# A change to a kernel

A Trainium2 kernel in raw Bass. Each change is traced through the code before it is run; then its result is given, and at the end why.

## The inputs

The reference program's inputs, by name, type and shape:

~~~text
x: float32 [6250, 32]
src: int32 [100000]
dst: int32 [100000]
edge_attr3_2x32: float32 [100000, 2, 32]
edge_attr_2: float32 [100000, 2]
edge_attr_3: float32 [100000, 3]
L0_gnn_W1a: float32 [32, 64]
L0_gnn_b1a: float32 [64]
L0_gnn_W2a: float32 [64, 64]
L0_gnn_b2a: float32 [64]
L0_gnn_W1b: float32 [64, 64]
L0_gnn_b1b: float32 [64]
L0_gnn_W2b: float32 [64, 32]
L0_gnn_b2b: float32 [32]
L1_gnn_W1: float32 [32, 32]
L1_gnn_b1: float32 [32]
L1_gnn_W2s: float32 [32, 64]
L1_gnn_b2s: float32 [64]
L1_gnn_W2d: float32 [32, 64]
L1_gnn_b2d: float32 [64]
L1_gnn_attn: float32 [1, 2, 32]
L2_gnn_weight: float32 [4, 4, 32, 32]
L3_gnn_stn1_w: float32 [125, 1, 64]
L3_gnn_stn1_b: float32 [64]
L3_gnn_stn2_w: float32 [125, 64, 64]
L3_gnn_stn2_b: float32 [64]
L3_gnn_stn3_w: float32 [64, 64]
L3_gnn_stn3_b: float32 [64]
L3_gnn_stn4_w: float32 [64, 3]
L3_gnn_stn4_b: float32 [3]
L3_gnn_conv_w: float32 [125, 32, 32]
L3_gnn_conv_b: float32 [32]
~~~

## The kernel

This version passes the check below. Parts that the changes do not touch are left out, as marked.

~~~python
from contextlib import ExitStack, contextmanager
import concourse.bass as bass
import concourse.mybir as mybir
import numpy as np
F32 = mybir.dt.float32
BF16 = mybir.dt.bfloat16
I32 = mybir.dt.int32
ALU = mybir.AluOpType
ACT = mybir.ActivationFunctionType
AX = mybir.AxisListType
N, E = 6250, 100000
D_IN, D_HID, HEADS = 32, 64, 2
K3 = 125
P = 128
NE = 784
PARTS = ((0, 80, 782), (80, 48, 780))
# ... lines 17 to 19 left out
KEYS = NB + 1
# ... lines 21 to 36 left out
class Phase:
    def __init__(self, nc):
        self.nc, self.made = nc, []
# ... lines 40 to 43 left out
    def sems(self, *names):
        return [self.sem(n) for n in names]
@contextmanager
def phase(nc):
    ph = Phase(nc)
    with ExitStack() as ctx:
        ph.ctx = ctx
        yield ph
    nc.clear_and_free_semaphores(ph.made)
    nc.all_engine_barrier()
class Chain:
    def __init__(self, eng, sem):
        self.eng, self.sem, self.n = eng, sem, 0
    def after(self, ins):
        ins.then_inc(self.sem, 1)
        self.n += 1
        self.eng.wait_ge(self.sem, self.n)
# ... lines 61 to 64 left out
    def until(self, n):
        self.eng.wait_ge(self.sem, n)
    def again(self):
        self.eng.sem_clear(self.sem)
        self.n = 0
class Landings:
    HALF = T // 2
    def __init__(self, ph, name, buffers):
        self.of = [ph.sems(f"{name}{b}a", f"{name}{b}b") for b in range(buffers)]
        self.seen = ph.sem("paced")
# ... lines 75 to 81 left out
    def wait(self, eng, b, groups):
        eng.wait_ge(self.of[b][0], groups * (16 * self.HALF))
        eng.sem_inc(self.seen, 1)
        eng.wait_ge(self.of[b][1], groups * (16 * self.HALF))
class Spare:
    WIDTH = 192
    def __init__(self, k, ph):
        self.of = sb(k, ph, "spare", [LO, T, self.WIDTH])
        self.cleared, self.seen = ph.sems("cleared", "spared")
# ... lines 91 to 100 left out
def sb(k, ph, name, shape, dt=F32):
    ctx = ph.ctx if ph is not None else k.ctx
    return ctx.enter_context(k.nc.sbuf_tensor(f"{name}_{k.nc.next_id()}", shape, dt))
def pb(k, ph, name, shape, dt=F32):
# ... lines 105 to 119 left out
def edge_loads(eng, to, of, width, sem):
    for first, count, each, edge in edge_parts():
        flat = of[edge * width:(edge + count * each) * width].rearrange("(p f) -> p f", p=count)
        eng.dma_start(to[first:first + count, 0:each * width], flat).then_inc(sem, 16)
# ... lines 124 to 138 left out
    return eng.snap(k.registers[eng.engine][t], min_val=0, max_val=NB - 1)
# ... lines 140 to 147 left out
class PsumColumns:
    def __init__(self, k, ph, rows=None):
        self.k = k
        self.rows = sb(k, ph, "rows", [LO, T, LO], BF16) if rows is None else rows
        self.of = pb(k, ph, "column16", [LO, LO, T], BF16)
        self.rowed, self.columned = ph.sems("rowed", "columned")
# ... lines 154 to 166 left out
def constants_phase(k, weights, x):
# ... lines 168 to 178 left out
    with phase(nc) as ph:
# ... lines 180 to 183 left out
        made, own, cleared, loaded = ph.sems("made", "own", "cleared", "loaded")
        with nc.Block() as block:
            @block.gpsimd
            def _(pool):
                nc.gpsimd.iota(col_i[:], pattern=[[1, LO]], base=0, channel_multiplier=0).then_inc(made, 1)
                nc.gpsimd.iota(lane_i[:], pattern=[[1, 1]], base=0, channel_multiplier=1).then_inc(made, 1)
                nc.gpsimd.iota(diff_i[:], pattern=[[1, LO]], base=0, channel_multiplier=-1).then_inc(made, 1)
# ... lines 191 to 205 left out
            def _(dve):
# ... lines 207 to 210 left out
                dve.wait_ge(made, 3)
# ... lines 212 to 222 left out
class TableWeights:
    WIDE, SLIM, TENT = K3 * D_HID, K3 * D_IN, 16 * D_IN
    def __init__(self, k, stn2_w, conv_w, tent_w):
        self.of = stn2_w, conv_w, tent_w
# ... lines 227 to 233 left out
    def load(self, eng, sem):
        stn2_w, conv_w, tent_w = self.of
        for n in range(2):
            to = self.raw_wide[n * D_HID:(n + 1) * D_HID, :]
            eng.dma_start(to.rearrange("p (k o) -> p k o", k=K3), stn2_w.rearrange("k i o -> i k o")).then_inc(sem, 16)
# ... lines 239 to 247 left out
    def parts(self, k, ph):
        self.thirds = sb(k, ph, "thirds", [LO, self.step * SPLIT_STEPS], BF16)
    STEPS = 4
# ... lines 251 to 260 left out
    def store_wide(self, eng, sem):
        eng.dma_start(self.wide, self.raw_wide[:]).then_inc(sem, 16)
    def store_slim(self, eng, sem):
        eng.dma_start(self.slim, self.thirds[:, 0:self.SLIM + self.TENT]).then_inc(sem, 16)
    STORES = 16 * 2
class Sorter:
# ... lines 267 to 273 left out
    def one_hots(self, k, dve, g, b, column=None):
        column = k.column[:, 0:KEYS] if column is None else column
        at = self.key[:, bass.ds(g * T, T), :].rearrange("p t a -> p (t a)")
        return dve.tensor_tensor(self.one[b][:].rearrange("p t (a h) -> p (t a) h", a=2),
                                 mid(column, 2 * T), last(at, KEYS), ALU.is_equal)
FILL = 26
FILLS = SLOTS // (LO * FILL)
def fill_rows(eng, rows, tile, sem, n, count=1):
    parts = rows.rearrange("(n p t) f -> n p (t f)", p=LO, t=FILL)[bass.ds(n, count)].rearrange("n p f -> p n f")
    of = tile[:].rearrange("p t f -> p (t f)")
    eng.dma_start(parts, mid(of, count)).then_inc(sem, 16)
def load_phase(k, s, src, dst, uv, uvw, s_rows):
    nc = k.nc
    with phase(nc) as ph:
# ... lines 288 to 293 left out
        loaded, own, drawn, filled, hot, counted, cleared, weighed = ph.sems(
# ... lines 295 to 354 left out
def starts_phase(k, s, lists):
    nc = k.nc
    rows = G
    with phase(nc) as ph:
# ... lines 359 to 364 left out
        numbered, own, ready, stored, loaded, cleared = ph.sems(
            "numbered", "own", "ready", "stored", "loaded", "cleared")
        with nc.Block() as block:
# ... lines 368 to 371 left out
            def _(dve):
# ... lines 373 to 380 left out
                for n in range(2):
                    at = slice(n * KEYS, (n + 1) * KEYS)
# ... lines 383 to 397 left out
            def _(sp):
                sp.wait_ge(ready, 1)
                for n in range(2):
                    sp.dma_start(lists[n].rearrange("(p t) -> p t", t=T), found_i[:, n, :]).then_inc(stored, 16)
                sp.wait_ge(stored, 32)
# ... lines 403 to 406 left out
def place_phase(k, s, carried, s_rows, d_rows):
    nc = k.nc
    pairs = NE // T // 2
    with phase(nc) as ph:
# ... lines 411 to 419 left out
        hot, ranked, own, placed, headed, seen, fetched, drawn, filled, split, stored = ph.sems(
            "hot", "ranked", "own", "placed", "headed", "seen", "fetched", "drawn", "filled", "split", "stored")
        brought = ph.sems("brought0", "brought1")
        scattered = Landings(ph, "scattered", 2)
        def at(x, b):
            return x[b][0:P, :, 0:4 * 2 * KEYS].rearrange("p c (t h) -> p c t h", t=4)
        spare = Spare(k, ph)
        with nc.Block() as block:
            @block.vector
            def _(dve):
# ... lines 430 to 435 left out
                with dve.Fori(0, pairs) as i:
                    c.again()
                    for b in range(2):
# ... lines 439 to 446 left out
                        c.after(dve.tensor_tensor(at(rank_p, b), at(rank_p, b), s.one[b][:].rearrange("p (c t) h -> p c t h", c=2), ALU.mult))
                        c.after(dve.tensor_reduce(slot[:].rearrange("p (c t) a -> p c (t a)", c=2),
                                                  at(rank_p, b).rearrange("p c t (a h) -> p c (t a) h", a=2), AX.X, ALU.add))
# ... lines 450 to 459 left out
            def _(pe):
                with pe.Fori(0, pairs) as i:
                    for b in range(2):
# ... lines 463 to 465 left out
                        def upon(half, first, count):
                            at = rank_p[b][0:P, half, (first - 4 * half) * 2 * KEYS:(first - 4 * half + count) * 2 * KEYS]
                            return at.rearrange("p (t h) -> p t h", t=count)
# ... lines 469 to 479 left out
            def _(act):
                def heads(i, b):
                    scattered.wait(act, b, i)
                    at8 = bass.ds((i * 2 + b) * T, T)
                    nc.scalar.copy(row_now[b][:, :, 0:7], s.head[:, at8, :]).then_inc(headed, 1)
                    nc.scalar.copy(row_now[b][:].bitcast(I32)[:, :, SRC:DST + 1], s.key_i[:, at8, :]).then_inc(headed, 1)
# ... lines 486 to 495 left out
            def _(sp):
# ... lines 497 to 508 left out
                k.table_w.store_wide(sp, stored)
# ... lines 510 to 514 left out
                k.table_w.store_slim(sp, stored)
                sp.wait_ge(stored, TableWeights.STORES)
# ... lines 517 to 540 left out
class Spline:
    WIDTH = 4 * 3 + 2 * 3 + 2 * 2 + 2
    def __init__(self, k, ph, count=T, room=None):
# ... lines 544 to 552 left out
    def cell(self, dve, c, at):
        frac, rest = self.side[:, :, 1, :], self.side[:, :, 0, :]
        c.after(dve.tensor_scalar(frac, at, 4.0, None, ALU.mult))
# ... lines 556 to 562 left out
        for scale, of, more in ((10.0, node, whole[:, :, 0]), (5.0, flat, whole[:, :, 1]), (3.0, flat, self.upper[:])):
# ... lines 564 to 608 left out
def turn_phase(k, s_rows, d_rows, h16, sums):
    nc = k.nc
    with phase(nc) as ph:
# ... lines 612 to 624 left out
        hot, based, own, turned, copied, widened, picked, joined, summed, ready, seen = ph.sems(
# ... lines 626 to 631 left out
        with nc.Block() as block:
# ... lines 633 to 707 left out
            def _(act):
                with act.Fori(0, QUADS) as i:
                    for b in range(4):
                        g = i * 4 + b
                        act.wait_ge(turned, g + 1)
                        nc.scalar.copy(turned_s[:], turned_p[:]).then_inc(copied, 1)
                        nc.scalar.copy(hot_s[b % 2][:], hot16[b % 2][:].rearrange("p l t -> p t l")).then_inc(widened, 1)
                        act.wait_ge(loaded[b], i * 16 + 16)
                        act.sem_inc(seen, 1)
                        nc.scalar.copy(k.head_s[:, tiles(g), NODE], row[b][:].bitcast(I32)[:, :, DST])
                        nc.scalar.copy(k.head_s[:, tiles(g), UV:SRC], row[b][:, :, UV:SRC])
                        act.wait_ge(picked, g + 1)
                        nc.scalar.copy(row[b][:].bitcast(BF16)[:, :, 2 * S_W:], feat_p[:, :, 0:3 * D_IN]).then_inc(joined, 1)
# ... lines 721 to 739 left out
def first_sum_phase(k, d_rows, dest):
    nc = k.nc
    with phase(nc) as ph:
# ... lines 743 to 748 left out
        hot, kept, summed, ready, seen, own = ph.sems("hot", "kept", "summed", "ready", "seen", "own")
        loaded = [ph.sem(f"loaded{b}") for b in range(4)]
        with nc.Block() as block:
# ... lines 752 to 775 left out
            def _(act):
                act.sem_inc(kept, 8)
                with act.Fori(0, QUADS) as i:
                    for b in range(4):
# ... lines 780 to 782 left out
                        nc.scalar.copy(k.lo_d[:, to], row[b][:, :, DLO]).then_inc(kept, 1)
                        nc.scalar.copy(k.src_d[:, to], row[b][:].bitcast(I32)[:, :, SRC]).then_inc(kept, 1)
# ... lines 785 to 800 left out
class Layer:
    def __init__(self, weights, biases, C, end=None):
        self.weights, self.biases, self.C, self.end = weights, biases, C, end
    def hold(self, k, ph, K, blocks, onwards):
        self.K, self.blocks, self.onwards, self.ways = K, blocks, onwards, blocks // onwards
        self.weight = sb(k, ph, "weight", [blocks * K, self.ways, onwards * self.C])
        across_nodes = self.end is not None
        self.bias = sb(k, ph, "bias", [onwards * self.C, 1] if across_nodes else [LO, self.C]) if self.biases else None
        self.loads = blocks * len(self.weights) + len(self.biases) * (onwards if across_nodes else 1)
    def clear(self, dve):
        return dve.memset(self.weight[:], 0.0)
    def load(self, eng, sem):
        for n in range(self.blocks):
            col = n % self.onwards * self.C
            for of in self.weights:
                to = self.weight[n * self.K:(n + 1) * self.K, n // self.onwards, col:col + of.shape[1]]
                eng.dma_start(to, of).then_inc(sem, 16)
                col += of.shape[1]
        col = 0
        for of in self.biases:
            width = of.shape[0]
            if self.end is None:
                eng.dma_start(self.bias[:, col:col + width], across(of)).then_inc(sem, 16)
            else:
                for n in range(self.onwards):
                    to = self.bias[n * self.C + col:n * self.C + col + width]
                    eng.dma_start(to, of.rearrange("(c a) -> c a", a=1), allow_slow_non_contiguous=True).then_inc(sem, 16)
            col += width
def dense_phase(k, src, K, layers, finish, behind=None, shelf=None):
    nc = k.nc
    S = len(layers) - 1
# ... lines 832 to 843 left out
    with phase(nc) as ph:
# ... lines 845 to 852 left out
        turned, back, taken, own, cleared, weighed, ready = ph.sems("turned", "back", "taken", "own", "cleared", "weighed", "ready")
        shelved, stored, storing = ph.sems("shelved", "stored", "storing")
        copied = [ph.sem(f"copied{s}") for s in range(S + 1)]
        made = [ph.sem(f"made{s}") for s in range(S)]
# ... lines 857 to 862 left out
        with nc.Block() as block:
            @block.sync
            def _(sp):
# ... lines 866 to 868 left out
                if shelf is not None:
                    table, of = shelf
                    rows = table.rearrange("(j p) f -> p j f", p=LO)
                    for n, (first, count) in enumerate(chunks):
                        sp.wait_ge(shelved, n + 1)
                        sp.sem_inc(storing, 1)
                        sp.dma_start(rows[:, first:first + count, :], of[:, first:first + count, :]).then_inc(stored, 16)
                    sp.wait_ge(stored, 16 * len(chunks))
            @block.tensor
            def _(pe):
                for step in range(len(chunks) + lags[-1]):
                    for s in range(S + 1, -1, -1):
# ... lines 881 to 885 left out
                        if s == 0:
                            if n >= 2:
                                pe.wait_ge(copied[0], n - 1)
                            for q, blocks in stacks(0, count):
                                of = src[:, first + q:first + q + blocks, :]
                                of = of.rearrange("p j f -> p (j f)") if blocks > 1 else src[:, first + q, :]
                                at = q // packs[0] * LO
                                m = nc.tensor.transpose(in_p[b][0:blocks * K, at:at + LO], of, k.ident[:])
# ... lines 894 to 902 left out
                        if s <= S:
# ... lines 904 to 909 left out
                            m.then_inc(made[s - 1], 1)
                        else:
                            if n >= 2:
                                pe.wait_ge(taken, n - 1)
                            for q, blocks in stacks(S, count):
                                at = q // packs[S] * LO
                                m = nc.tensor.matmul(out_p[b][:, q:q + blocks, :].rearrange("p j f -> p (j f)"),
                                                     of[0:blocks * layer.K, at:at + LO], layer.weight[0:blocks * layer.K, 0, 0:blocks * C_out],
# ... lines 918 to 920 left out
            def _(act):
                for step in range(len(chunks) + lags[-2] + 1):
                    for s in range(S, -1, -1):
# ... lines 924 to 928 left out
                        if s == 0:
                            act.wait_ge(turned, n + 1)
                            if n >= 2:
                                act.wait_ge(made[0] if S else back, n - 1)
                            nc.scalar.copy(stage[0][b][0:rows, 0:cols], in_p[b][0:rows, 0:cols]).then_inc(copied[0], 1)
# ... lines 934 to 937 left out
                        else:
# ... lines 939 to 941 left out
                            act.wait_ge(made[s - 1], n + 1)
                            if n >= 2:
                                act.wait_ge(made[s] if s < S else back, n - 1)
# ... lines 945 to 947 left out
            def _(dve):
# ... lines 949 to 952 left out
                def raised(s, n):
# ... lines 954 to 959 left out
                    dve.wait_ge(made[s - 1], n + 1)
                    if n >= 2:
                        dve.wait_ge(made[s] if s < S else back, n - 1)
# ... lines 963 to 995 left out
def copy_to(dest):
    def finish(dve, c, made, bias, first, count):
        to = dest[:, first:first + count, :]
        return dve.tensor_copy(to, made) if bias is None else dve.tensor_tensor(to, made, bias, ALU.add)
# ... lines 1000 to 1011 left out
def over_zero_to(dest):
    def finish(dve, c, made, bias, first, count):
        to = dest[:, first:first + count, :]
        c.after(dve.tensor_tensor(to, made, bias, ALU.add))
        return dve.tensor_scalar(to, to, 0.0, None, ALU.max)
    return finish
def add_to(dest):
    def finish(dve, c, made, bias, first, count):
        to = dest[:, first:first + count, :]
        c.after(dve.tensor_tensor(to, to, bias, ALU.add))
        return dve.tensor_tensor(to, to, made, ALU.add)
# ... lines 1023 to 1031 left out
def add_phase(k, dest, other):
    def body(dve, c, ph):
        dve.tensor_tensor(dest[:], dest[:], other[:], ALU.add)
    dve_phase(k, body)
def norm_phase(k, x, dest):
    nc = k.nc
    with phase(nc) as ph:
        mean, var, root = (sb(k, ph, n, [LO, NB]) for n in ("mean", "var", "root"))
        cent, sq = sb(k, ph, "cent", [LO, NB, D_IN]), sb(k, ph, "sq", [LO, NB, D_IN])
        own, ready, rooted = ph.sems("own", "ready", "rooted")
# ... lines 1042 to 1059 left out
def elu_phase(k, v, C, bias=None, degree=None):
    nc = k.nc
    with phase(nc) as ph:
        low, d = sb(k, ph, "low", [LO, NB, C]), sb(k, ph, "d", [LO, NB])
        own, ready, exped = ph.sems("own", "ready", "exped")
# ... lines 1065 to 1084 left out
class Table:
    STEPS = 4
    def __init__(self, k, ph, src, K, weights, C, rows, side, wide, piece, table, tail=None, shared=False, banks=5, zs=2):
        self.k, self.src, self.K, self.C, self.rows, self.side = k, src, K, C, rows, side
# ... lines 1089 to 1094 left out
        self.parts = len(self.counts)
        self.pieces = -(-self.parts // piece)
# ... lines 1097 to 1099 left out
        self.takers = [s % 2 if shared else 0 for s in range(2 * self.parts)]
# ... lines 1101 to 1111 left out
        self.taken, self.seen, self.flipped, self.copied, self.made, self.weighed = ph.sems(
            "taken", "seen", "flipped", "copied", "made", "weighed")
        self.ready, self.waited, self.asked = ph.sems("ready", "waited", "asked")
        self.out = ph.sems("out_scalar", "out_vector")
        self.stored = [ph.sem(f"stored{z}") for z in range(zs)]
# ... lines 1117 to 1119 left out
        for to, of in zip(self.weights, self.weights_of):
            sp.dma_start(to[:], of).then_inc(self.weighed, 16)
        sp.wait_ge(self.weighed, 16 * len(self.weights))
    def parts_of(self, h):
        return range(h * self.piece, min(self.parts, (h + 1) * self.piece))
    def rows_of(self, h):
        return sum(self.counts[q] for q in self.parts_of(h))
    def store(self, sp, g, b, i):
        cells, unit = self.cells, self.unit
        to = self.flat[:, bass.ds(g, 1), :].rearrange("p a (c r u) -> p (a c) r u", c=cells, r=self.rows)
        for h in range(self.pieces):
            nth, upto = b * self.pieces + h, b * self.parts + self.parts_of(h)[-1] + 1
            for e in sorted(set(self.takers)):
                sp.wait_ge(self.out[e], (i + 1) * self.of_pair(e) + self.of_pair(e, upto))
                sp.sem_inc(self.asked, 1)
            first, rows = self.starts[self.parts_of(h)[0]], self.rows_of(h)
            of = self.z[nth % self.zs][:, 0:rows * cells * unit].rearrange("p (c r u) -> p c r u", c=cells, r=rows)
            sp.dma_start(to[:, :, first:first + rows, :].rearrange("p c r u -> p c (r u)"),
                         of.rearrange("p c r u -> p c (r u)")).then_inc(self.stored[nth % self.zs], 16)
# ... lines 1139 to 1145 left out
        to, rest = self.now[b], self.rest[b][:]
# ... lines 1147 to 1154 left out
    def begin_copies(self, act):
        act.sem_inc(self.out[0], self.of_pair(0))
        act.wait_ge(self.flipped, 1)
        self.k.nc.scalar.copy(self.turned[0][:], self.turned_p[:, 0:len(self.stacks), :]).then_inc(self.copied, 1)
    def take(self, eng, copy, taker, g, b, i):
        C, side, unit, cells, wide = self.C, self.side, self.unit, self.cells, self.wide * self.C
        for h in range(self.pieces):
            nth = b * self.pieces + h
            mine = [q for q in self.parts_of(h) if self.takers[b * self.parts + q] == taker]
            if not mine:
                continue
            z, first, rows = self.z[nth % self.zs], self.starts[self.parts_of(h)[0]], self.rows_of(h)
            eng.wait_ge(self.stored[nth % self.zs], (i * (2 * self.pieces // self.zs) + nth // self.zs) * 16)
            eng.sem_inc(self.seen if taker == 0 else self.waited, 1)
            if self.tail is not None:
                to = window(z[:], wide, [(unit, cells * rows), (1, unit - wide)])
                copy(to, self.tail[:, bass.ds(g, 1), :].broadcast_to([LO, cells * rows, unit - wide]))
            for q in mine:
                r, n = self.starts[q] - first, self.counts[q]
                eng.wait_ge(self.made, g * self.parts + (q + 1))
                to = window(z[:], r * unit, [(rows * unit, cells), (unit, n), (1, wide)])
                of = window(self.made_p[(b * self.parts + q) % self.banks][:], 0, [(self.step * C, cells), (side * C, n), (1, wide)])
                copy(to, of).then_inc(self.out[taker], 1)
    def scalar(self, act, g, b, i, more=True):
        nc = self.k.nc
        if more:
            act.wait_ge(self.flipped, g + 2)
            nc.scalar.copy(self.turned[1 - b][:], self.turned_p[:, 0:len(self.stacks), :]).then_inc(self.copied, 1)
        self.take(act, nc.scalar.copy, 0, g, b, i)
# ... lines 1184 to 1192 left out
    def multiply(self, pe, g, b, i, parts):
        nc, banks, one, pair = self.k.nc, self.banks, self.side * self.C, 2 * self.parts
        if parts[0] == 0:
            pe.wait_ge(self.copied, g + 1)
            pe.sem_inc(self.ready, 1)
        for q in parts:
            s = b * self.parts + q
            had = s - banks if s >= banks else max(n for n in range(pair) if n % banks == s % banks)
            e = self.takers[had]
            pe.wait_ge(self.out[e], (i + 1 if s >= banks else i) * self.of_pair(e) + self.of_pair(e, had + 1))
            w, at = self.counts[q] * one, self.starts[q] * one
            for n, (stack, weight, rows) in enumerate(self.terms):
                m = nc.tensor.matmul(self.made_p[s % banks][:, 0:w], self.turned[b][0:rows, stack, :],
                                     weight[0:rows, at:at + w], start=n == 0, stop=n == len(self.terms) - 1)
            m.then_inc(self.made, 1)
    def finish(self, eng):
        whole = NB // 2 * (2 * self.pieces // self.zs)
        for z in range(self.zs):
            eng.wait_ge(self.stored[z], 16 * (whole + sum(n % self.zs == z for n in range(self.pieces))))
def table_phase(k, *args, **kw):
    with phase(k.nc) as ph:
# ... lines 1214 to 1217 left out
        with k.nc.Block() as block_:
# ... lines 1219 to 1223 left out
            def _(dve):
# ... lines 1225 to 1229 left out
                with dve.Fori(0, NB // 2 - 1) as i:
                    c.again()
                    for b in range(2):
                        dve.wait_ge(table.flipped, i * 2 + (b + 1))
                        table.three(dve, c, block(i * 2 + (b + 2)), b)
                        if shared:
                            table.take(dve, dve.tensor_copy, 1, i * 2 + b, b, i)
                dve.wait_ge(table.flipped, NB - 2)
                table.three(dve, c, table.src[:, NB - 1, :], 0)
                if shared:
                    for g in range(NB - 3, NB):
                        table.take(dve, dve.tensor_copy, 1, g, g % 2, g // 2)
# ... lines 1242 to 1248 left out
            @block_.tensor
            def _(pe):
                table.flip(pe, 0, 0)
                pe.wait_ge(table.weighed, 16 * len(table.weights))
                with pe.Fori(0, NB // 2) as i:
                    for b in range(2):
                        g = i * 2 + b
                        table.flip(pe, g + 1, 1 - b)
                        table.multiply(pe, g, b, i, range(table.parts))
                table.multiply(pe, NB - 1, 0, NB // 2, range(table.parts))
class PairTable:
# ... lines 1260 to 1266 stand in the diff
        self.unit, self.col = wide * C, 5 * C
        self.flat = table.rearrange("(j p c) f -> p j (c f)", j=NB, p=LO)
        self.weights_of = weights
        self.weights = sb(k, ph, "weights", [LO, self.PARTS * self.col])
        self.now = sb(k, ph, "now", [LO, 2, self.K])
        self.turned = sb(k, ph, "turned", [LO, LO])
        self.z = [sb(k, ph, "z", [LO, self.PIECE * self.cells * self.unit]) for _ in range(self.ZS)]
        self.turned_p = pb(k, ph, "turned_p", [LO, LO])
# ... lines 1275 to 1281 stand in the diff
    def pieces(self, blocks):
        return [(h, j) for h in range(self.PARTS // self.PIECE) for j in range(blocks)]
    def uses(self, z):
        return sum((2 * h + j) % self.ZS == z for h, j in self.pieces(2))
    def at(self, q, j, blocks):
        return q * blocks + j
    def store(self, sp, i, blocks=2):
# ... lines 1289 to 1295 stand in the diff
                         self.z[z][:].rearrange("p (c x) -> p c x", c=cells)).then_inc(self.stored[z], 16)
    def sync(self, sp):
        sp.dma_start(self.weights[:], self.weights_of).then_inc(self.weighed, 16)
        sp.wait_ge(self.weighed, 16)
        with sp.Fori(0, self.PAIRS) as i:
            self.store(sp, i)
        self.store(sp, self.PAIRS, 1)
        for z in range(self.ZS):
            last_one = sum((2 * h) % self.ZS == z for h in range(self.PARTS // self.PIECE))
            sp.wait_ge(self.stored[z], 16 * (self.PAIRS * self.uses(z) + last_one))
    def pair(self, dve, i):
# ... lines 1307 to 1311 left out
    def single_ahead(self, dve):
        dve.wait_ge(self.flipped, self.PAIRS)
        dve.sem_inc(self.seen, 1)
        dve.tensor_copy(self.now[:, 0, :], self.src[:, NB - 1, :]).then_inc(self.taken, 1)
    def flip(self, pe, i):
        pe.wait_ge(self.taken, i + 1)
        pe.sem_inc(self.ready, 1)
        pe.wait_ge(self.copied, i)
        of = self.now[:].rearrange("p a k -> p (a k)")
        self.k.nc.tensor.transpose(self.turned_p[:], of, self.k.ident[:]).then_inc(self.flipped, 1)
    def multiply(self, pe, i, parts, blocks=2):
        nc, K = self.k.nc, self.K
        if parts[0] == 0:
            pe.wait_ge(self.copied, i + 1)
            pe.sem_inc(self.ready, 1)
# ... lines 1327 to 1334 stand in the diff
    def turned_copy(self, act, i, blocks=2):
        act.wait_ge(self.flipped, i + 1)
        act.wait_ge(self.made, i * self.STEPS)
# ... lines 1338 to 1366 stand in the diff
        self.K, self.C = K, C
        self.table = dram(k, "corners", [NN * self.CELLS * 25 * self.WIDE, C])
    def making_pairs(self, h, weights):
        return h, weights, self.C, self.WIDE, self.table
    def making(self, h, weights):
        return h, self.K, weights, self.C, 25, 5, self.WIDE, 5 if self.C == D_HID else 3, self.table
AHEAD = 3
class Indices:
    def __init__(self, k, ph, of, buffers=4):
        self.of, self.ahead = of, buffers - 1
        self.now = [sb(k, ph, "now", [LO, T], I32) for _ in range(buffers)]
        self.ready, self.seen = ph.sem("indexed"), ph.sem("seen")
# ... lines 1379 to 1385 left out
        to, H = self.now[b][:, n * T // 2:(n + 1) * T // 2], T // 2
# ... lines 1387 to 1391 left out
def gather(pool, to, table, indices, i, b, gathered, half=None, spare=None):
# ... lines 1393 to 1402 left out
def second_sum_phase(k, table, dest, making):
    nc = k.nc
    with phase(nc) as ph:
# ... lines 1406 to 1409 left out
        hot, summed, own, seen, filed = ph.sems("hot", "summed", "own", "seen", "filed")
        gathered = Landings(ph, "gathered", 4)
        indices = Indices(k, ph, k.src_d)
        other = PairTable(k, ph, *making)
        spare = Spare(k, ph)
        with nc.Block() as block:
            @block.gpsimd
            def _(pool):
                spare.begin(pool)
                with pool.Fori(0, QUADS) as i:
                    for b in range(4):
                        pool.wait_ge(indices.ready, i * 4 + (b + 1))
                        pool.sem_inc(seen, 1)
                        gather(pool, got, table, indices, i, b, gathered, spare=spare)
            @block.vector
            def _(dve):
                c = Chain(dve, own)
# ... lines 1427 to 1433 stand in the diff
                    load_blocks(k, dve, k.of_dst, g - 1)
                    now = blocks_of(k, dve)
                    dve.wait_ge(summed, g + 1)
                    for t in range(T):
                        to = at_block(dest, now[t])
                        c.after(dve.tensor_tensor(to, to, sum_p[1 - b2][:, t, :], ALU.add))
                    indices.put(dve, g + 3, (b + 3) % 4)
                with dve.Fori(0, other.PAIRS - 1) as i:
                    c.again()
                    for b in range(4):
# ... lines 1444 to 1454 stand in the diff
                    to = at_block(dest, block_of(k, dve, t))
                    c.after(dve.tensor_tensor(to, to, sum_p[(G - 1) % 2][:, t, :], ALU.add))
            def sums(pe, i, b):
                g, b2 = i * 4 + b, b % 2
                pe.wait_ge(hot, g + 1)
                gathered.wait(pe, b, i + 1)
                for t in range(T):
                    for n in range(3):
                        m = nc.tensor.matmul(sum_p[b2][:, t, :], hot_d[b2][:, :, t], got[b][:, t, n * D_HID:(n + 1) * D_HID],
                                             start=n == 0, stop=n == 2)
                m.then_inc(summed, 1)
            @block.sync
            def _(sp):
                other.sync(sp)
            @block.tensor
            def _(pe):
                nc.tensor.matmul(sum_p[1][:].rearrange("p t f -> p (t f)"), k.zero16[:], zeros(k),
                                 start=True, stop=True).then_inc(summed, 1)
                other.flip(pe, 0)
                pe.wait_ge(other.weighed, 16)
                quarters = (0, 7, 13, 19, other.PARTS)
                with pe.Fori(0, other.PAIRS) as i:
                    for b in range(4):
                        other.multiply(pe, i, range(quarters[b], quarters[b + 1]))
                        if b == 3:
                            other.flip(pe, i + 1)
                        sums(pe, i, b)
                other.multiply(pe, other.PAIRS, range(other.PARTS), 1)
                for i in range(other.PAIRS, QUADS):
# ... lines 1484 to 1486 left out
            def _(act):
                act.dma_start(k.lod_by_lane.rearrange("(g p t) -> p g t", p=LO, t=T),
                              k.lo_d[:, 0:G * T].rearrange("p (g t) -> p g t", t=T)).then_inc(filed, 16)
                other.scalar(act)
                act.wait_ge(filed, 16)
def tent_phase(k, table, t16, dest):
    nc = k.nc
    W = 2 * D_IN + 4
    RING, NINE = 8, 9
    with phase(nc) as ph:
# ... lines 1497 to 1508 left out
        hot, based, crossed, widened, picked, taken, summed, own, stepped, seen = ph.sems(
# ... lines 1510 to 1518 left out
        rows = k.lo_rows.rearrange("(g x) -> g x", g=G)
# ... lines 1520 to 1524 left out
        with nc.Block() as block:
# ... lines 1526 to 1591 left out
            def _(act):
                def cross(g, quad, b8):
# ... lines 1594 to 1599 left out
                    steps.after(m)
                    nc.scalar.activation(to, to, ACT.Relu, bias=1.0, scale=-1.0).then_inc(crossed, 1)
                def group_of(g, b8):
                    act.wait_ge(hot, g + 1)
                    nc.scalar.copy(hot_s[b8 % 4][:], hot16[b8 % 4][:].rearrange("p l t -> p t l")).then_inc(widened, 1)
                steps = Chain(act, stepped)
# ... lines 1606 to 1608 left out
                with act.Fori(0, LAPS) as i:
                    steps.again()
# ... lines 1611 to 1616 left out
            def _(pe):
                def pick(quad, n):
                    pe.wait_ge(crossed, quad * 4 + 8)
                    pe.wait_ge(taken, quad + 1)
                    for b in range(4):
                        load_blocks(k, pe, k.of_src, quad * 4 + b)
                        now = blocks_of(k, pe)
                        for t in range(T):
                            at = (b * T + t) * NINE
                            m = nc.tensor.matmul(here_p[n][:, at:at + NINE], crossed_s[n * 4 + b][:, :, t],
# ... lines 1627 to 1652 left out
class Corners:
# ... lines 1654 to 1659 left out
    def some(self, g, part, at, dims):
        span = Convolution.SPAN
        return window(g[:], (part * self.PART * span + at) * self.C, dims)
    def part(self, dve, c, at, weights, msg, part):
        C, tile = self.C, (Convolution.SPAN * self.C, self.PART)
        now = slice(part * self.PART, (part + 1) * self.PART)
        for n in range(4):
            v = self.some(at, part, n // 2 * 15 + n % 2 * 3, [tile, (C, 2), (1, C)])
            m = dve.tensor_tensor(v, v, last(weights[:, now, 2 * n:2 * n + 2], C), ALU.mult)
        c.after(m)
        for a in range(2):
            to = self.some(at, part, a * 15, [tile, (3 * C, 2), (1, C)])
            m = dve.tensor_tensor(to, to, self.some(at, part, a * 15 + 1, [tile, (3 * C, 2), (1, C)]), ALU.add)
        c.after(m)
        return dve.tensor_tensor(msg[:, :, now], self.some(at, part, 0, [(15 * C, 2), tile, (1, C)]),
                                 self.some(at, part, 3, [(15 * C, 2), tile, (1, C)]), ALU.add)
    def weigh(self, dve, c, at, weights, prod):
        for n in range(4):
            m = dve.tensor_tensor(prod[:, :, 2 * n:2 * n + 2, :], self.corner(at, n // 2, n % 2, 0, 2),
# ... lines 1679 to 1682 left out
def spline_phase(k, conv, dest):
    nc = k.nc
    C = conv.C
    with phase(nc) as ph:
# ... lines 1687 to 1696 left out
        hot, based, weighed, widened, summed, own, seen = ph.sems("hot", "based", "weighed", "widened", "summed", "own", "seen")
# ... lines 1698 to 1701 left out
        with nc.Block() as block:
# ... lines 1703 to 1735 left out
            def _(act):
                with act.Fori(0, QUADS) as i:
                    for b in range(4):
                        g = i * 4 + b
                        act.wait_ge(based, g + 1)
                        nc.scalar.copy(weight[b % 2], k.spline_w[:, tiles(g), :]).then_inc(weighed, 1)
                        act.wait_ge(hot, g + 1)
                        nc.scalar.copy(hot_s[b][:], hot16[b][:].rearrange("p l t -> p t l")).then_inc(widened, 1)
# ... lines 1744 to 1759 left out
class Splits:
    STEPS = 4
    def __init__(self, k, ph, shape):
        self.rest, self.seen = sb(k, ph, "rest", shape), ph.sem("seen")
# ... lines 1764 to 1771 left out
def lanes_phase(k):
    nc = k.nc
    full, rest = G * T // LO, G * T % LO
    with phase(nc) as ph:
        lanes = sb(k, ph, "lanes", [LO, full + 1, LO], BF16)
        turned_p = pb(k, ph, "turned_p", [LO, full + 1, LO], BF16)
        turned, copied, filed = ph.sems("turned", "copied", "filed")
        with nc.Block() as block:
# ... lines 1780 to 1785 left out
            def _(act):
                act.wait_ge(turned, 1)
                nc.scalar.copy(lanes[:, 0:full, :], turned_p[:, 0:full, :]).then_inc(copied, 1)
                nc.scalar.copy(lanes[0:rest, full, :], turned_p[0:rest, full, :]).then_inc(copied, 1)
# ... lines 1790 to 1793 left out
def score_phase(k, table, feat, d_rows, a):
# ... lines 1795 to 1798 left out
    with phase(nc) as ph:
# ... lines 1800 to 1819 left out
        loaded, stored = ([ph.sem(f"{n}{b}") for b in range(4)] for n in ("loaded", "stored"))
# ... lines 1821 to 1824 left out
        rows, rows_by_lane = (x.rearrange("(g x) -> g x", g=G) for x in (k.lod_rows, k.lod_by_lane))
# ... lines 1826 to 1835 left out
        def over_quads(eng, step, end, again=None):
# ... lines 1837 to 1839 left out
            with eng.Fori(0, LAPS) as i:
# ... lines 1841 to 1847 left out
        with nc.Block() as block:
            @block.sync
            def _(sp):
# ... lines 1851 to 1863 left out
                def step(q, h, b):
# ... lines 1865 to 1878 left out
                    if fixed(q, 0, QUADS - 1):
                        sp.wait_ge(stored[b], q * 32 + 32)
# ... lines 1881 to 1901 left out
            def _(dve):
# ... lines 1903 to 1929 left out
                def maxima(g, count, b2):
# ... lines 1931 to 1933 left out
                    at = over[b2][:].rearrange("p l t h -> p (l t) h")
                    half = LO // 2
                    c.after(dve.scalar_tensor_tensor(at, last(apart[b2][:].rearrange("p l t -> p (l t)"), HEADS), -BIG, at, ALU.mult, ALU.add))
# ... lines 1937 to 2008 left out
            def _(act):
                def turn(g, b):
                    act.wait_ge(earlied, g * 16 + 16)
                    act.sem_inc(seen, 1)
                    steps.after(nc.scalar.activation(early[:], early[:], ACT.Abs, bias=k.lane[:], scale=-1.0))
                    nc.scalar.activation(turned_s[b][:], early[:], ACT.Relu, bias=1.0, scale=-1.0).then_inc(turned, 1)
                def cross(g, q, h, b):
# ... lines 2016 to 2018 left out
                    if fixed(q, 2, QUADS):
                        act.wait_ge(stored[b], q * 32 - 32)
# ... lines 2021 to 2025 left out
                def step(q, h, b):
# ... lines 2027 to 2035 left out
                    if fixed(q, 0, QUADS):
                        act.wait_ge(multiplied, g + 1)
                        act.sem_inc(seen, 1)
                        act.dma_start(group(a.prods, g), prod[b][:]).then_inc(stored[b], 16)
                        act.wait_ge(crossed, g + 1)
                        act.dma_start(group(a.turned, g), turned16[h * 4 + b][:]).then_inc(stored[b], 16)
                steps = Chain(act, stepped)
                for g in range(4):
                    turn(g, g)
                over_quads(act, step, QUADS + 2, steps.again)
                for b in range(4):
                    act.wait_ge(stored[b], QUADS * 32)
def factors_phase(k, lists, a):
    nc = k.nc
    M = G * T
    with phase(nc) as ph:
# ... lines 2052 to 2055 left out
        loaded, own, ready, exped, filed = ph.sems("loaded", "own", "ready", "exped", "filed")
# ... lines 2057 to 2104 left out
def message_phase(k, a, dest, conv, shift):
    nc = k.nc
    H, C = T * HEADS, conv.C
    with phase(nc) as ph:
# ... lines 2109 to 2118 left out
        picked, weighed, exped, based_d, summed_d, hot_made, own, fetched, seen = ph.sems(
# ... lines 2120 to 2128 left out
        hot, based_s, summed_s, asked, stepped = ph.sems("hot", "based_s", "summed_s", "asked", "stepped")
        asked_p, fetched_a = ph.sems("asked_p", "fetched_a")
# ... lines 2131 to 2138 left out
        with nc.Block() as block:
# ... lines 2140 to 2151 left out
            def _(pool):
                with pool.Fori(0, G // 2) as i:
                    for b in range(2):
                        def half(n):
                            pool.wait_ge(indices.ready, i * 4 + (2 * b + n + 1))
                            pool.sem_inc(asked, 1)
# ... lines 2158 to 2193 left out
            def _(dve):
                c = Chain(dve, own)
                def sums_and_softmax(g, b):
# ... lines 2197 to 2205 left out
                    made = c.step(dve.tensor_reduce(total[:], per_head(ex), AX.X, ALU.add))
                    c.until(added)
                    added = add(1)
                    c.until(made)
                    made = c.step(dve.reciprocal(total[:], total[:]))
                    c.until(added)
                    added = add(2)
                    c.until(made)
                    made = c.step(dve.tensor_tensor(per_head(ex), per_head(ex), last(total[:], D_IN), ALU.mult))
                    c.until(added)
                    added = add(3)
                    c.until(made)
# ... lines 2218 to 2258 left out
            def _(act):
                steps = Chain(act, stepped)
                def one_hots(g, b2):
                    act.wait_ge(summed_s, g)
                    act.sem_inc(fetched_a, 1)
                    nc.scalar.copy(lo_now[:, 0], k.lo_d[:, tiles(g)])
                    steps.after(nc.scalar.copy(lo_now[:, 1], k.lo_s[:, tiles(g)]))
# ... lines 2266 to 2277 left out
                with act.Fori(0, QUADS) as i:
                    steps.again()
                    for b in range(4):
# ... lines 2281 to 2285 left out
                        at = per_head(prod[b])
# ... lines 2287 to 2380 left out
def program(nc, x, src, dst, edge_attr3_2x32, edge_attr_2, edge_attr_3, W1a, b1a, W2a, b2a, W1b, b1b, W2b, b2b,
# ... lines 2382 to 2386 left out
    with ExitStack() as ctx:
# ... lines 2388 to 2438 left out
        with phase(nc) as ph:
            stored = ph.sem("stored")
            with nc.Block() as block:
                @block.sync
                def _(sp):
                    full = (NB - 1) * LO
                    sp.dma_start(out[0:full].rearrange("(j p) f -> p j f", p=LO), k.xs[:, 0:NB - 1, :]).then_inc(stored, 16)
                    sp.dma_start(out[full:N], k.xs[0:LAST, NB - 1, :]).then_inc(stored, 16)
                    sp.wait_ge(stored, 32)
# ... lines 2448 to 2467 left out
~~~

## The check

Each version is built for the chip and then run in the instruction-level simulator with its race detector on. The run must end, and the outputs must be finite and agree with the reference within bounds. A version can fail by a data race, a semaphore race, a deadlock, NaN or inf, wrong values, a read of memory that it has not written, or a refusal by the build. The simulator fills memory that was never written with NaN and refuses most reads of bytes that still belong to an earlier tile.

## Change 1, to the kernel above

~~~diff
--- before.py
+++ after.py
@@ -1260,7 +1260,6 @@
     PAIRS, PARTS = NB // 2, 25
     STEPS = 2 * PARTS
     BANKS, ZS, PIECE = 4, 4, 5
-    BEFORE = (48, 49, 46, 47)
     def __init__(self, k, ph, src, weights, C, wide, table):
         self.k, self.src, self.K, self.C = k, src, D_HID, C
         self.wide, self.cells = wide, 4 // (wide - 1)
@@ -1275,7 +1274,8 @@
         self.made_p = [pb(k, ph, f"made_p{n}", [LO, 512]) for n in range(self.BANKS)]
         self.taken, self.seen, self.flipped, self.copied, self.made, self.weighed = ph.sems(
             "taken", "seen", "flipped", "copied", "made", "weighed")
-        self.ready, self.waited, self.asked, self.out = ph.sems("ready", "waited", "asked", "out")
+        self.ready, self.waited, self.asked, self.looked = ph.sems("ready", "waited", "asked", "looked")
+        self.out = ph.sems("out0", "out1")
         self.stored = [ph.sem(f"stored{z}") for z in range(self.ZS)]
     def steps(self, blocks):
         return [(q, j) for q in range(self.PARTS) for j in range(blocks)]
@@ -1289,7 +1289,7 @@
         cells, unit, rows = self.cells, self.unit, self.PIECE
         for h, j in self.pieces(blocks):
             z = (2 * h + j) % self.ZS
-            sp.wait_ge(self.out, i * self.STEPS + (self.STEPS + self.at(h * rows + rows - 1, j, blocks) + 1))
+            sp.wait_ge(self.out[j], i * self.PARTS + (self.PARTS + h * rows + rows))
             sp.sem_inc(self.asked, 1)
             to = self.flat[:, bass.ds(i * 2 + j, 1), :].rearrange("p a (c r u) -> p (a c) r u", c=cells, r=self.PARTS)
             sp.dma_start(to[:, :, h * rows:h * rows + rows, :].rearrange("p c r u -> p c (r u)"),
@@ -1327,8 +1327,7 @@
         for q in parts:
             for j in range(blocks):
                 s = 2 * q + j
-                had = self.STEPS + self.at(q - 2, j, blocks) if q >= 2 else self.BEFORE[s]
-                pe.wait_ge(self.out, i * self.STEPS + (had + 1))
+                pe.wait_ge(self.out[j], i * self.PARTS + (self.PARTS + q - 1))
                 rows = slice(j * K, (j + 1) * K)
                 nc.tensor.matmul(self.made_p[s % self.BANKS][:, 0:self.col], self.turned[rows, :],
                                  self.weights[rows, q * self.col:(q + 1) * self.col], start=True, stop=True).then_inc(self.made, 1)
@@ -1338,29 +1337,33 @@
         act.sem_inc(self.waited, 1)
         rows = blocks * self.K
         self.k.nc.scalar.copy(self.turned[0:rows, :], self.turned_p[0:rows, :]).then_inc(self.copied, 1)
-    def take(self, act, i, blocks=2):
+    def take(self, eng, copy, seen, i, j, parts, blocks=2):
         C, cells, unit, rows = self.C, self.cells, self.unit, self.PIECE
-        for q, j in self.steps(blocks):
+        for q in parts:
             h, r = q // rows, q % rows
             n = 2 * h + j
             z = self.z[n % self.ZS]
             if r == 0:
-                act.wait_ge(self.stored[n % self.ZS], i * (16 * self.uses(n % self.ZS)) + 16 * (n // self.ZS))
-                act.sem_inc(self.waited, 1)
-            act.wait_ge(self.made, i * self.STEPS + (self.at(q, j, blocks) + 1))
+                eng.wait_ge(self.stored[n % self.ZS], i * (16 * self.uses(n % self.ZS)) + 16 * (n // self.ZS))
+                eng.sem_inc(seen, 1)
+            eng.wait_ge(self.made, i * self.STEPS + (self.at(q, j, blocks) + 1))
             to = window(z[:], r * unit, [(rows * unit, cells), (1, unit)])
             of = window(self.made_p[(2 * q + j) % self.BANKS][:], 0, [((self.wide - 1) * C, cells), (1, unit)])
-            self.k.nc.scalar.copy(to, of).then_inc(self.out, 1)
+            copy(to, of).then_inc(self.out[j], 1)
+    def odd(self, dve, i, parts):
+        self.take(dve, dve.tensor_copy, self.looked, i, 1, parts)
+    def even(self, act, i, blocks=2):
+        self.take(act, self.k.nc.scalar.copy, self.waited, i, 0, range(self.PARTS), blocks)
     def scalar(self, act):
-        act.sem_inc(self.out, self.STEPS)
+        act.sem_inc(self.out[0], self.PARTS)
         act.wait_ge(self.flipped, 1)
         self.k.nc.scalar.copy(self.turned[:], self.turned_p[:]).then_inc(self.copied, 1)
         with act.Fori(0, self.PAIRS - 1) as i:
-            self.take(act, i)
+            self.even(act, i)
             self.turned_copy(act, i + 1)
-        self.take(act, self.PAIRS - 1)
+        self.even(act, self.PAIRS - 1)
         self.turned_copy(act, self.PAIRS, 1)
-        self.take(act, self.PAIRS, 1)
+        self.even(act, self.PAIRS, 1)
 class Convolution:
     WIDE, SPAN, CELLS = 3, 20, 2
     def __init__(self, k, K, C):
@@ -1427,7 +1430,9 @@
                 fill_columns(k, dve, c, column16)
                 indices.first(dve)
                 other.pair(dve, 0)
+                dve.sem_inc(other.out[1], other.PARTS)
                 c.after(dve.memset(dest[:], 0.0))
+                quarters = (0, 7, 13, 19, other.PARTS)
                 def group_of(i, b):
                     g, b2 = i * 4 + b, b % 2
                     one_hot(dve, hot_d[b2][:], column16[:], k.lo_d[:, tiles(g)]).then_inc(hot, 1)
@@ -1444,11 +1449,14 @@
                         group_of(i, b)
                         if b == 1:
                             other.pair_ahead(dve, i)
+                        other.odd(dve, i, range(quarters[b], quarters[b + 1]))
                 for i in range(other.PAIRS - 1, QUADS):
                     for b in range(4):
                         group_of(i, b)
                         if i == other.PAIRS - 1 and b == 1:
                             other.single_ahead(dve)
+                        if i < other.PAIRS:
+                            other.odd(dve, i, range(quarters[b], quarters[b + 1]))
                 dve.wait_ge(summed, G + 1)
                 load_blocks(k, dve, k.of_dst, G - 1)
                 for t in range(T):
~~~

### Trace

1. The diff, hunk by hunk.
- `BEFORE = (48, 49, 46, 47)` goes.
- The single semaphore `out` becomes the pair `out0`, `out1`, and `looked` is added.
- `store` on the sync queue waits on `out[j]` with base `i * PARTS + PARTS`.
- `multiply` on the tensor queue waits on `out[j]` for `i * PARTS + (PARTS + q - 1)`, for every q.
- `take` gains engine, copy, j and parts. `odd` runs j=1 on the vector queue and `even` runs j=0 on the scalar queue. `scalar` primes `out[0]` with 25.
- The vector block of `second_sum_phase` primes `out[1]` with 25, defines `quarters`, and calls `odd` after each group of trips 0 to 23.

2. Constants. N is 6250, so NB is 49 blocks of 128 and PAIRS is 24. PARTS is 25, STEPS 50, BANKS 4, ZS 4 and PIECE 5. For the transfers WIDE=3 and C=64, so `unit` is 192, `cells` is 2 and `col` is 320.

3. Banks. Matmul (q, j) writes `made_p[(2q + j) % 4]`. An even q uses banks 0 and 1, an odd q banks 2 and 3. Within a pair the earlier user of the bank is (q-2, j). Across pairs, q=0 follows q=24, since 24 is even, and q=1 follows q=23. The removed table agrees: 48 and 49 are (24,0) and (24,1), while 46 and 47 are (23,0) and (23,1).

4. Operands of the new vector copy. It reads PSUM at `window(made_p, 0, [(128, 2), (1, 192)])`; the last element is 128+191=319, within 320 columns. It writes SBUF `z` in F32. VectorE may read PSUM with one tensor input, and this copy has one. Legal.

5. Does `z` remain protected with two takers? Piece n=2h+j uses n%4, so j=0 holds z0 and z2, and j=1 holds z1 and z3. The uses per pair are 3, 3, 2, 2. The wait `i*16*uses + 16*(n//4)` at n=9, i=1 is 48+32=80 on stored[1]: three stores from pair 0 and two from pair 1. That is exactly every earlier store of z1.

6. Store side. At i=0, h=0, j=1 the wait is out[1] >= 25+5=30: the primer and five takes, q=0..4. At i=23, h=4 it is 575+25+25=625, all 24 pairs and the primer. The final single block uses only j=0 at i=24, reaching 600+25+25=650 on out[0]; `even(act, PAIRS, 1)` supplies 25 there. The counts close.

7. Can the vector queue lock against the tensor queue? The tensor order is multiply(quarter b), flip if b is 3, then sums. The vector order is group_of(b), then odd(quarter b). group_of waits `summed, g + 1`, which is the opening increment plus sums up to g-1. Those lie before multiply(quarter b) in tensor order. multiply of q=7 at b=1 needs five-plus-one odd takes (q up to 5), and odd(quarter 0) has covered 0..6. Inside a quarter, odd(q) needs matmul q, which needs take q-2. `pair_ahead` at b=1 stands before flip at b=3. At trip 23 `single_ahead` stands likewise before that trip's flip, and `if i < other.PAIRS` calls odd for i=23 only. No cycle shows in the printed lines; the body of `pair_ahead` is left out.

8. Now the new tensor wait, `i*25 + 25 + q - 1`.
- q=2, i=0: 26, the primer and take q=0. Correct.
- q=24, i=0: 48, the primer and takes 0..22. Correct.
- q=1, i=1: 50, the primer and all 25 takes of pair 0. More than q=23 requires.
- q=0, i=1: 49, the primer and 24 takes, q=0..23. The bank's former user is q=24, which is number 25 and would need 50.
The old line waited for had+1=49 or 50 of a count primed with 50 and increasing 50 per pair: for s=1, i=1 that was 50+49+1=100, the completed take (24,1). The new line is short by one at q=0. For i=0 the shortage is harmless, since the primer is 25 and the bank has no earlier reader.

9. Does another wait repair q=0, j=0? `multiply` with parts[0]==0 waits `copied, i + 1`. The copy that raises it, `turned_copy(act, i)`, is issued after `even(act, i-1)` on the scalar queue. ScalarE is strict FIFO per the Trainium skill's advanced engine and TensorE pages, and the take (24,0) stands immediately ahead of that copy. The scalar path thus puts a later completion on the same engine between take and matmul, and bank 0 is plausibly covered by it.

10. Does it repair j=1? That take runs on the vector queue. `turned_copy` waits `flipped, i + 1` and `made, i * self.STEPS`. At i=1 the second is 50: matmul (24,1) has finished writing bank 1. It says nothing of the vector read of bank 1. So `copied >= 2` is reachable while that read is under way.

11. Follow the remaining tensor waits between matmul (24,1) of pair 0 and matmul (0,1) of pair 1.
- flip(1): `taken >= 2`, raised by pair_ahead at b=1, before odd(quarter 3).
- flip(1): `copied >= 1`, from the scalar opening.
- sums(0,3): `hot >= 4`, raised by `one_hot` at the head of group_of(0,3). In vector order that is before `odd(range(19, 25))`.
- sums(0,3): gathered, for g=3, whose indices were put no later than group 0 by `indices.put(dve, g + 3, ...)`.
- multiply(1): `copied >= 2`, as in step 10, then out[0] >= 49 for matmul (0,0), then out[1] >= 49.
None carries the completion of take (24,1). The next vector evidence would be out[1]=50, first requested at q=1, after the write of bank 1 is issued.

12. Conflict: the vector `tensor_copy` reads `made_p[1][:, 0:320]` for (24,1) of pair i-1, and the matmul (0,1) of pair i writes the same 320 columns. The PSUM page of the Trainium skill states that a TensorE write and a VectorE read on one bank and quadrant at once raise a collision, and nothing arbitrates. It recurs for i=1..23. In the closing single block only j=0 is multiplied, so bank 1 is left alone.

13. Remaining places. The sem_inc of `out[1]` and all its later increments come from the vector queue, so the count has one source. `looked` is incremented only. The vector and scalar takers read disjoint banks, 1/3 against 0/2. `c.again()` clears only `own`, which `take` does not touch.

14. Weighing. Store, `z`, operand legality and progress hold. The wait for q=0 is one take short, and on the vector side no other path orders the read of bank 1 before its overwrite. In practice the read may often end first, because sums and the turned copy lie between, so values would probably stay right; a detector that follows ordering would report the pair at trip 1. Forecast: a data race on `made_p[1]`.

Verdict before the run: it fails with a data race (chance of passing: 6 in 100).

### Result

The version failed with a data race.

~~~text
PsumBankConflict: PSUM bank conflict (core 0): PE WRITE(made_p1_4295) and the earlier DVE READ(made_p1_4295) both use PSUM bank 4, partitions 0-31, and nothing orders them: the earlier instruction is DVE instruction #4655 and engine PE is only synchronized with DVE instructions through #4654.
Prior Instruction I-5111 : DVE TensorCopy wait:S[made_4302]>=R[DVE_tmp_5108] out=[dt.float32@z_4290_set+768:[[1920, 128], [960, 2], [1, 192]]] in=[dt.float32@made_p1_4295_set:[[512, 128], [128, 2], [1, 192]]]  update:S[out1_4309]++1
Current Instruction I-6419 :  PE Matmult wait:S[out1_4309]>=R[PE_tmp_6414] out=[dt.float32@made_p1_4295_set:[[512, 128], [1, 320]]] in=[dt.float32@weights_4286_set+512000:[[8000, 64], [1, 320]], dt.float32@turned_4288_set+8192:[[128, 64], [1, 128]]] start_tensor_calc=True stop_tensor_calc=True tile_size=(64, 128) tile_position=(64, 0)  update:S[made_4302]++1
~~~

## Trying a fix

Steps 8 to 12 found it. Bank 4 is `made_p1_4295`; the ordered #4654 is take 23, the unordered #4655 is take 24, the TensorCopy at `z` offset 768, row 4. At q=0 the wait needs `i * self.PARTS + self.PARTS`, so `q - 1` must stop at zero.

~~~diff
--- before.py
+++ after.py
@@ -1328,5 +1328,5 @@
             for j in range(blocks):
                 s = 2 * q + j
-                pe.wait_ge(self.out[j], i * self.PARTS + (self.PARTS + q - 1))
+                pe.wait_ge(self.out[j], i * self.PARTS + (self.PARTS + max(q - 1, 0)))
                 rows = slice(j * K, (j + 1) * K)
                 nc.tensor.matmul(self.made_p[s % self.BANKS][:, 0:self.col], self.turned[rows, :],
~~~

At q=0 both takers must now have finished all 25 takes of the previous pair; the other counts stay. Take (24, j) needs only matmuls already issued and earlier stores, so no cycle arises. At i=0 the primer of 25 suffices, and the single block asks 625 of `out[0]`, which 24 pairs and the primer reach. The left-out body of `pair_ahead` or another fault hidden behind this first message remains the risk. Chance of passing: 90 in 100.

The patched version passed the check.

The run confirms that no race, deadlock or second fault is left under the check; the patched version was not run on a chip. The patch cures the fault: `max(q - 1, 0)` raises only the q=0 wait by one take. For j=1 it gives up the overlap of take (24,1) with the next pair's matmul (0,1), an overlap on one bank that was never allowed; for j=0 the wait on `copied` already kept the two apart, if step 9 is right. The split between two takers stays.

## Why change 1 failed

The deciding rule comes from the message and the Trainium skill's PSUM page: a TensorE write and a VectorE read of one bank and quadrant need an order, whatever their timing.

Before the change, one `out` count waited through `BEFORE`, and at s=1, i=1 it asked for 50+49+1=100, which includes take (24,1).

On a chip. The page says overlap raises `PSUM_COLLISION` and mostly gives wrong read data. A chip is exposed whenever the two overlap; how often is not run.

The trace in hindsight. Step 8 decided it, and steps 10 to 12 closed the other paths for j=1.

One false citation. Step 9: "strict FIFO per the Trainium skill's advanced engine and TensorE pages". The TensorE page states it; the advanced page gives only queue depths. The counts 80 in step 5, 30, 625 and 650 in step 6, and 48 and 100 in step 8 recount correctly.

Steps 7 and 11 leaned on the left-out body of `pair_ahead`. The message settles the ordering doubt, since it finds no order after DVE instruction #4654, and the passing run of the patched version supports the no-deadlock reading of step 7. Step 9's "plausibly covered" for bank 0 is likely right but not named by the message. Step 14's "values would probably stay right" is not run.

To carry over. When one completion count is split per engine and a table of previous bank users becomes a formula, recompute the wait for the first steps of the second trip against the last user of each bank. Check too that any other wait relied on follows the reader's completion and not only the writer's.
